# A change to a kernel

A Trainium2 kernel in Tile. Each change is traced through the code before it is run; then its result is given, and at the end why.

## The inputs

The reference program's inputs, by name, type and shape:

~~~text
L0_attn_x: float32 [4, 2048, 256]
L0_attn_qkv_w: float32 [256, 768]
L0_attn_qkv_b: float32 [768]
L0_attn_out_w: float32 [256, 256]
L0_attn_out_b: float32 [256]
L0_ffn_gate_w: float32 [16, 256]
L0_ffn_gate_bias: float32 [16]
L0_ffn_w1: float32 [16, 192, 256]
L0_ffn_w2: float32 [16, 256, 192]
L0_ffn_w3: float32 [16, 192, 256]
L0_ffn_ws1: float32 [192, 256]
L0_ffn_ws2: float32 [256, 192]
L0_ffn_ws3: float32 [192, 256]
L0_c: float32 [4, 256]
L0_wmod: float32 [256, 1536]
~~~

## The kernel

This version passes the check below. Parts that the changes do not touch are left out, as marked.

~~~python
from contextlib import ExitStack
import concourse.bass as bass
import concourse.tile as tile
from concourse import mybir
from concourse.masks import make_causal_mask, make_identity
from concourse._compat import with_exitstack
F32 = mybir.dt.float32
FR = mybir.dt.float32r
BF = mybir.dt.bfloat16
U32 = mybir.dt.uint32
I32 = mybir.dt.int32
AF = mybir.ActivationFunctionType
ALU = mybir.AluOpType
AX = mybir.AxisListType
P = 128
B, T, D = 4, 2048, 256
H, HD = 16, 16
NG = 4
BT = 512
NQ = T // BT
NB = B * NQ
E, I = 16, 192
EW = 2 * 2 * I + 2 * D
N = B * T
TT = 512
REG = N + TT
NT = (4 * N + E * (TT - 1)) // TT
ROW = D + 4 + 4 + 8
VG = 4 * (HD + 1) + 16
SCALE = HD**-0.5
EPS = 1e-5
NEG = -1e30
class Background:
    def __init__(self):
        self.queue = []
        self.bank = 0
        self.pulled = 0
    def add(self, gen):
        self.queue.append(gen)
        if len(self.queue) == 1:
            self.ready()
    def ready(self):
        if self.queue:
            self.bank = next(self.queue[0])
    def pull(self, n=1, banks=99):
        used = 0
        while n > 0 and self.queue and used + self.bank <= banks:
            used += self.bank
            n -= 1
            self.pulled += 1
            try:
                self.bank = next(self.queue[0])
            except StopIteration:
                self.queue.pop(0)
                self.bank = 0
                self.ready()
        return used
    def drain(self, to=0):
        while len(self.queue) > to:
            self.pull(1)
# ... lines 61 to 78 left out
):
    nc = tc.nc
    PSUM = bass.MemoryType.PSUM
    EN = mybir.EngineType
    const = ctx.enter_context(tc.tile_pool(name="const", bufs=1))
    dram = ctx.enter_context(tc.tile_pool(name="dram", bufs=1, space=bass.MemoryType.DRAM))
    ident = const.tile([P, P], F32, name="ident")
    make_identity(nc, ident)
    mhalf = const.tile([P, 4], F32, name="mhalf")
    nc.vector.memset(mhalf, -0.5)
    cT = const.tile([P, 2, B], F32, name="cT")
    nc.sync.dma_start(cT, c)
    gwT = const.tile([P, 2, E], F32, name="gwT")
    nc.sync.dma_start(gwT, gate_w)
    gbias = const.tile([P, E], F32, name="gbias")
    nc.sync.dma_start(gbias, gate_bias.partition_broadcast(P))
    bef = const.tile([P, E, E], F32, name="bef")
    nc.sync.dma_start(bef, before.partition_broadcast(P))
    sml = const.tile([P, 3, E], F32, name="sml")
    nc.sync.dma_start(sml, small.partition_broadcast(P))
    befb = const.tile([P, E, E], BF, name="befb")
    nc.vector.tensor_copy(befb, bef)
    iota, first, steps = (sml[:, k, :] for k in range(3))
    iota_p = const.tile([P, 1], F32, name="iota_p")
    nc.gpsimd.iota(iota_p, [[0, 1]], base=0, channel_multiplier=1, allow_small_or_imprecise_dtypes=True)
    earlier = const.tile([P, P], BF, name="earlier")
# ... lines 105 to 109 left out
    ones = const.tile([P, P], BF, name="ones")
    nc.vector.memset(ones, 1.0)
    xs = dram.tile([E * REG, ROW], F32, name="xs")
    yd = dram.tile([4 * N + NT * TT, D], F32, name="yd")
    aside = const.tile([P, TT // P], F32, name="aside")
# ... lines 115 to 118 left out
    four = const.tile([P, 4], F32, name="four")
# ... lines 120 to 122 left out
    with tc.tile_pool(name="zero", bufs=1) as zp:
        zeros = zp.tile([P, TT // P, ROW], F32, name="zeros")
# ... lines 125 to 131 left out
    mod = const.tile([P, 4, B], F32, name="mod")
    def gate(pool, g, name):
        sign = pool.tile(list(g.shape), F32, name=f"sign{name}")
        nc.vector.tensor_scalar(sign, g, 0.0, 2.0, ALU.is_ge, ALU.mult)
        nc.vector.tensor_scalar_add(sign, sign, -1.0)
        mag = pool.tile(list(g.shape), F32, name=f"mag{name}")
        nc.vector.tensor_scalar_mul(mag, g, -1.0)
        nc.vector.tensor_max(mag, mag, g)
        nc.vector.tensor_scalar_max(mag, mag, 0.25)
        nc.vector.tensor_mul(g, sign, mag)
    with tc.tile_pool(name="modw", bufs=1) as mw, tc.tile_pool(
        name="modp", bufs=1, space=PSUM
    ) as mp:
        wm = mw.tile([P, 2, 6 * D], F32, name="wm")
        nc.sync.dma_start(wm, wmod.rearrange("(k p) n -> p k n", p=P))
        sg = mw.tile([P, 2, B], F32, name="sg")
        nc.scalar.activation(sg, cT, AF.Sigmoid)
        nc.vector.tensor_mul(sg, sg, cT)
        pm = mp.tile([P, 4, B], F32, name="pm")
# ... lines 151 to 161 left out
        rows = mw.tile([B, 4, D], F32, name="rows")
        for m in range(4):
            pr = mp.tile([B, D], F32, name=f"pr{m}")
# ... lines 165 to 176 left out
        rowd = dram.tile([B, 4 * D], F32, name="rowd")
        nc.sync.dma_start(rowd, rows.rearrange("b m d -> b (m d)"))
    x1d = [dram.tile([P, 4 * D], F32, name=f"x1d{n}") for n in range(NB)]
    hTd = [dram.tile([P, 2 * BT], F32, name=f"hTd{n}") for n in range(NB)]
    rowx = const.tile([P, NB, 4, 4], U32, name="rowx")
    run = const.tile([P, E], F32, name="run")
    nc.vector.tensor_copy(run, first)
    between = const.tile([1, 1], F32, name="between")
    def normalise(xb, pools, xn=None):
        mv = pools.tile([P, 4, 2], F32, tag="mv", name="mv")
        for t in range(4):
            st = pools.tile([P, 6], F32, tag="bst", name="bst")
            nc.vector.bn_stats(st, xb[:, t, :])
            nc.vector.bn_aggr(mv[:, t, :], st)
        yield 0
        rs = pools.tile([P, 4], F32, tag="rs", name="rs")
        nc.vector.tensor_scalar_add(rs, mv[:, :, 1], EPS)
        nc.gpsimd.tensor_tensor(rs, rs, mhalf, ALU.pow)
        yield 0
        if xn is None:
            xn = pools.tile([P, 4, D], F32, tag="xn", name="xn", bufs=1)
        for t in range(4):
            nc.vector.tensor_scalar(
                xn[:, t, :], xb[:, t, :], mv[:, t, 0:1], rs[:, t : t + 1], ALU.subtract, ALU.mult
            )
        return xn
    def transposed(rows, to, pools, psum, tag, evict):
        hT = pools.tile([P, 2, BT], F32, tag=to, name=to, bufs=1)
        for k in range(2):
            if k:
                yield 1
            pt = psum.tile([P, BT], F32, tag=tag, name="pt")
            for t in range(4):
                nc.tensor.transpose(
                    pt[:, t * P : (t + 1) * P], rows[:, t, k * P : (k + 1) * P], ident
                )
            evict(hT[:, k, :], pt, k)
        return hT
    def route(lg, tp):
        sc = tp.tile([P, 4, E], F32, tag="sc", name="sc")
# ... lines 217 to 220 left out
        sb = tp.tile([P, 4, E], F32, tag="sb", name="sb")
        nc.vector.tensor_add(sb, sc, gbias.unsqueeze(1).to_broadcast([P, 4, E]))
        sg = sb.rearrange("p t (g e) -> p (t g) e", e=4)
        prs = tp.tile([P, 16, 6], F32, tag="prs", name="prs", bufs=1)
# ... lines 225 to 227 left out
        gs = tp.tile([P, 4, 4], F32, tag="gs", name="gs")
        nc.vector.tensor_reduce(gs.rearrange("p t g -> p (t g)"), prs, AX.X, ALU.max)
        yield 0
        def ranks(v, k, allowed):
# ... lines 232 to 235 left out
            gt = tp.tile(full, BF, tag=f"gt{k}", name=f"gt{k}", bufs=1)
            nc.vector.tensor_tensor(gt, other, own, ALU.is_gt)
            eq = tp.tile(full, BF, tag=f"eq{k}", name=f"eq{k}", bufs=1)
# ... lines 239 to 254 left out
            rk = tp.tile([P, 4, k], F32, tag=f"rk{k}", name=f"rk{k}")
# ... lines 256 to 258 left out
        am = tp.tile([P, 4, E], BF, tag="am", name="am")
# ... lines 260 to 269 left out
        ch = tp.tile([P, 4, E], F32, tag="ch", name="ch")
        nc.vector.scalar_tensor_tensor(ch, re, 4.0, am, ALU.is_lt, ALU.mult)
        w = tp.tile([P, 4, E], F32, tag="w", name="w")
        nc.vector.tensor_mul(w, ch, sc)
        den = tp.tile([P, 4], F32, tag="den", name="den")
        nc.vector.tensor_reduce(den, w, AX.X, ALU.add)
        nc.vector.tensor_scalar_add(den, den, 1e-20)
        nc.vector.reciprocal(den, den)
        nc.vector.tensor_mul(w, w, den.unsqueeze(2).to_broadcast([P, 4, E]))
        nc.vector.tensor_scalar_mul(w, w, 2.5)
        yield 0
        return re, ch, w
    modbs = [None]
    def send(n, xp, tp, psum, tag):
        yield 0
        row = xp.tile([P, 4, ROW], F32, tag="xs", name="row")
        xb = row[:, :, :D]
        nc.sync.dma_start(xb, x1d[n].rearrange("p (t d) -> p t d", d=D))
        for _ in range(3):
            yield 0
        if n % NQ == 0:
            modb = tp.tile([P, 2, D], F32, tag="modb", name="modb", bufs=1)
            nc.sync.dma_start(
                modb.rearrange("p m d -> p (m d)"), rowd[n // NQ, D : 3 * D].partition_broadcast(P)
            )
            modbs[0] = modb
        h = yield from normalise(xb, tp, xb)
        yield 0
        for m, op in ((1, ALU.mult), (0, ALU.add)):
            for t in (slice(0, 2), slice(2, 4)):
                nc.gpsimd.tensor_tensor(
                    h[:, t], h[:, t], modbs[0][:, m, :].unsqueeze(1).to_broadcast([P, 2, D]), op
                )
                yield 0
        yield 1
        def evict(to, pt, k):
            nc.scalar.copy(to, pt)
        hT = yield from transposed(h, "hT2", tp, psum, tag, evict)
        nc.sync.dma_start(hTd[n], hT.rearrange("p k t -> p (k t)"))
        yield 0
        yield 1
        lg = psum.tile([P, 4, E], F32, tag=tag, name="lg")
        for t in range(4):
            for k in range(2):
                nc.tensor.matmul(
                    lg[:, t, :],
                    lhsT=hT[:, k, t * P : (t + 1) * P],
# ... lines 317 to 321 left out
        chb = tp.tile([P, 4, E], BF, tag="chb", name="chb")
# ... lines 323 to 325 left out
        pk = psum.tile([P, 2, 4, E], F32, tag=tag, name="pk")
# ... lines 327 to 334 left out
        pos = tp.tile([P, 4, E], F32, tag="pos", name="pos")
# ... lines 336 to 339 left out
        sel = tp.tile(full, F32, tag="sel", name="sel", bufs=1)
# ... lines 341 to 349 left out
        for of, to in (
            (pos.unsqueeze(2).to_broadcast(full), None),
            (w.unsqueeze(2).to_broadcast(full), row[:, :, D + 4 : D + 8]),
            (iotas, row[:, :, D : D + 4]),
        ):
            each = tp.tile(full, F32, tag="each", name="each", bufs=1)
            nc.vector.tensor_mul(each, sel, of)
            if to is None:
                got = tp.tile([P, 4, 4], F32, tag="got", name="got", bufs=1)
# ... lines 359 to 379 left out
    qd = [dram.tile([2 * NG * P, BT], F32, name=f"qd{n}") for n in range(NB)]
    kd = [dram.tile([2 * NG * P, BT], F32, name=f"kd{n}") for n in range(NB)]
    vd = [dram.tile([P, NG, 4, VG], F32, name=f"vd{n}") for n in range(NB)]
    with ExitStack() as actx:
        acst = actx.enter_context(tc.tile_pool(name="acst", bufs=1))
        kvp = actx.enter_context(tc.tile_pool(name="kv", bufs=3))
        xp = actx.enter_context(tc.tile_pool(name="xa", bufs=1))
        tp = actx.enter_context(tc.tile_pool(name="ta", bufs=2))
        ep = actx.enter_context(tc.tile_pool(name="ea", bufs=5))
        psp = actx.enter_context(tc.tile_pool(name="ps", bufs=3, space=PSUM))
        pop = actx.enter_context(tc.tile_pool(name="po", bufs=1, space=PSUM))
        wps = actx.enter_context(tc.tile_pool(name="wps", bufs=1, space=PSUM))
        actx.enter_context(tc.manual_schedule(engines={EN.PE, EN.Activation, EN.DVE, EN.Pool}))
        idb = acst.tile([P, P], BF, name="idb")
        nc.vector.tensor_copy(idb, ident)
        mask = acst.tile([P, 4, P], BF, name="mask")
        make_causal_mask(nc, mask[:, 0, :], NEG)
        for t in range(1, 4):
            nc.vector.tensor_copy(mask[:, t, :], mask[:, 0, :])
        pick = acst.tile([P, P], FR, name="pick")
# ... lines 400 to 402 left out
        wqkv = acst.tile([P, 2, 3 * D], F32, name="wqkv")
        nc.sync.dma_start(wqkv, qkv_w.rearrange("(k p) n -> p k n", p=P))
        bqkv = acst.tile([P, 3 * D], F32, name="bqkv")
        nc.sync.dma_start(bqkv, qkv_b.partition_broadcast(P))
        wo = acst.tile([P, 2, D], F32, name="wo")
        nc.sync.dma_start(wo, out_w)
        ob = acst.tile([P, D], F32, name="ob")
        nc.sync.dma_start(ob, out_b.partition_broadcast(P))
        rp = acst.tile([P, T // P, 2, 2, HD // 2], F32, name="rp")
        nc.sync.dma_start(rp, rope)
        mparts, mbs = [], []
        for n in range(2):
            t_ = acst.tile([P, 4, 4, 2 + NQ], F32, name=f"mparts{n}")
            nc.gpsimd.memset(t_, NEG)
            mparts.append(t_)
            t_ = acst.tile([P, 4, P], FR, name=f"mb{n}")
            nc.gpsimd.memset(t_.bitcast(F32), 0.0)
            mbs.append(t_)
        va_new = acst.tile([P, NG, 4, VG], F32, name="va")
# ... lines 422 to 425 left out
        def prologue(n):
            b, qb = divmod(n, NQ)
            yield 0
            xb = xp.tile([P, 4, D], F32, tag="xp", name="xb")
            nc.sync.dma_start(xb, x[n * BT : (n + 1) * BT, :].rearrange("(t p) d -> p t d", p=P))
            for _ in range(3):
                yield 0
            xn = yield from normalise(xb, tp)
            yield 1
            def evict(to, pt, k):
                nc.scalar.activation(
                    to,
                    pt,
                    AF.Identity,
                    bias=mod[:, k, b : b + 1],
                    scale=mod[:, 2 + k, b : b + 1],
                )
            hT = yield from transposed(xn, "hT", tp, wps, "w", evict)
            high = tp.tile([P, 4, BT], FR, tag="high", name="high", bufs=1)
            low = tp.tile([P, 4, BT], FR, tag="low", name="low", bufs=1)
            rest = None
            def lower(cols, whole):
                nc.gpsimd.tensor_tensor(
                    low[:, :, cols], whole, high[:, :, cols].bitcast(F32), ALU.subtract
                )
            for t in range(4):
                lT = [hT[:, k, t * P : (t + 1) * P] for k in range(2)]
                yield 1
                pq = wps.tile([P, BT], F32, tag="w", name="pq")
                for k in range(2):
                    nc.tensor.matmul(
                        pq, lhsT=lT[k], rhs=wqkv[:, k, : 2 * D], start=(k == 0), stop=(k == 1)
                    )
                qk = tp.tile([P, 2 * D], F32, tag="qk", name="qk", bufs=1)
                nc.vector.tensor_add(qk, pq, bqkv[:, : 2 * D])
                yield 0
                if rest is not None:
                    lower(*rest)
                yield 1
                pv = wps.tile([P, D], F32, tag="w", name="pv")
                for k in range(2):
                    nc.tensor.matmul(
                        pv, lhsT=lT[k], rhs=wqkv[:, k, 2 * D :], start=(k == 0), stop=(k == 1)
                    )
# ... lines 470 to 477 left out
                for s in range(2):
                    yield 0
                    r_ = tp.tile(full, F32, tag=f"r{s}", name=f"r{s}", bufs=1)
# ... lines 481 to 492 left out
                pt = wps.tile([P, 4, P], F32, tag="w", name="ptq")
                for c_ in range(4):
                    nc.tensor.transpose(
                        pt[:, c_, :],
                        xr[:, 8 * c_ : 8 * c_ + 8, :].rearrange("p h d -> p (h d)"),
                        ident,
                    )
                cols = slice(t * P, (t + 1) * P)
                nc.scalar.copy(high[:, :, cols], pt)
                whole = tp.tile([P, 4, P], F32, tag="whole", name="whole", bufs=1)
                nc.scalar.copy(whole, pt)
                rest = (cols, whole)
            yield 0
            lower(*rest)
            for c_ in range(4):
                yield 0
                to = (qd, kd)[c_ // 2][n].rearrange("(h part d) t -> part h d t", part=4, d=HD)
                to = to[:, 8 * (c_ % 2) : 8 * (c_ % 2) + 8]
                for part in range(4):
                    of = (high, low, *((high, low) if c_ < 2 else (low, high)))[part]
                    nc.sync.dma_start(to[part], of[:, c_, :].bitcast(F32))
            nc.sync.dma_start(vd[n], va_new)
        qts, kts, vas = {}, {}, {}
        def pairs(rows, g):
            return rows[2 * g * P : (2 * g + 2) * P, :].rearrange("(q p) t -> p q t", p=P)
        def load(i):
            n, g = divmod(i, NG)
            b, qb = divmod(n, NQ)
            qt = kvp.tile([P, 2, BT], FR, tag="qt", name="qt")
            nc.sync.dma_start(qt.bitcast(F32), pairs(qd[n], g))
            kt = kvp.tile([P, 2, T], FR, tag="kt", name="kt")
            va = kvp.tile([P, T // P, VG], F32, tag="vg", name="vg")
            for kb in range(qb + 1):
                m = b * NQ + kb
                nc.sync.dma_start(
                    kt[:, :, kb * BT : (kb + 1) * BT].bitcast(F32), pairs(kd[m], g)
                )
                nc.sync.dma_start(va[:, 4 * kb : 4 * kb + 4, :], vd[m][:, g])
            qts[i], kts[i], vas[i] = qt, kt, va
        mts = {}
        def row_max(i):
            n, g = divmod(i, NG)
            qb = n % NQ
            qt, kt = qts[i], kts[i]
            parts = mparts[i % 2]
            for q in range(2):
                def scores(ps, t, key, width, to, start=True, stop=True):
                    for half in range(2):
                        rows = slice(64 * half, 64 * half + 64)
                        nc.tensor.matmul(
                            ps[:, half, to : to + width],
                            lhsT=qt[rows, q, t * P : (t + 1) * P],
                            rhs=kt[rows, q, key : key + width],
                            start=start,
                            stop=stop,
                            skip_group_check=True,
                        )
                def best(ps, to, width):
                    nc.vector.tensor_reduce(to, ps[:, :, :width], AX.X, ALU.max)
                mine = parts[:, 2 * q : 2 * q + 2]
                for kb in range(qb):
                    for t in range(4):
                        yield 0
                        ps = psp.tile([P, 2, BT], F32, tag="s", name="ps")
# ... lines 557 to 559 left out
                ps = psp.tile([P, 2, BT], F32, tag="s", name="ps")
# ... lines 561 to 577 left out
                for t in range(1, 4):
                    yield 0
                    ps = psp.tile([P, 2, BT], F32, tag="s", name="ps")
# ... lines 581 to 583 left out
            negm = tp.tile([P, 2, 2, 4], F32, tag="negm", name="negm")
            nc.vector.tensor_reduce(
                negm.rearrange("p q h t -> p (q h) t"),
                parts[:, :, :, : 2 + qb],
                AX.X,
                ALU.max,
                negate=True,
            )
            mb = mbs[i % 2].rearrange("p t (h q e) -> p q h t e", h=2, q=2)
            for q in range(2):
                nc.vector.tensor_copy(mb[:, q, :, :, 0], negm[:, q])
                nc.vector.tensor_sub(mb[:, q, :, :, 1], negm[:, q], mb[:, q, :, :, 0].bitcast(F32))
            yield 1
            pm = wps.tile([P, BT], F32, tag="w", name="pmx")
            for t in range(4):
                nc.tensor.transpose(
                    pm[:, t * P : (t + 1) * P], mbs[i % 2][:, t, :].bitcast(F32), ident
                )
            mt = tp.tile([P, BT], FR, tag="mt", name="mt")
            nc.scalar.copy(mt, pm)
            mts[i] = mt
        def max_pieces(i):
            return 8 * (i // NG % NQ + 1)
        atoks = {}
        def divided(i, osb):
            n, g = divmod(i, NG)
            yield 1
            if g == 0:
                while n and n - 1 not in turned:
                    ends.pull(1)
                atoks[n] = tp.tile([P, 4, D], F32, tag="atok", name="atok", bufs=1)
            pt = wps.tile([P, 4, P], F32, tag="w", name="pot")
            for t in range(4):
                nc.tensor.transpose(pt[:, t, :], osb[:, t * P : (t + 1) * P], ident)
            each = pt.rearrange("p t (j e) -> p t j e", e=32)
            rl = tp.tile([P, 4, 4], F32, tag="rl", name="rl")
            nc.vector.reciprocal(rl, each[:, :, :, 0])
            nc.vector.tensor_tensor(
                atoks[n][:, :, 64 * g : 64 * g + 64].rearrange("p t (j e) -> p t j e", e=HD),
                each[:, :, :, 1 : HD + 1],
                rl.unsqueeze(3).to_broadcast([P, 4, 4, HD]),
                ALU.mult,
            )
            if g == NG - 1:
                ends.add(finish(n))
        turned, gates = set(), {}
        def finish(n):
            b = n // NQ
            yield 0
            if n % NQ == 0:
                garow = tp.tile([P, 2 * H, 2, HD // 2], F32, tag="r1", name="garow", bufs=1)
                garow = garow.rearrange("p h a e -> p (h a e)")[:, :D]
                nc.sync.dma_start(garow, rowd[b, :D].partition_broadcast(P))
                wog = tp.tile([P, 2, D], F32, tag="wog", name="wog", bufs=1)
                nc.gpsimd.tensor_tensor(
                    wog, wo, garow.unsqueeze(1).to_broadcast([P, 2, D]), ALU.mult
                )
                obg = tp.tile([P, D], F32, tag="obg", name="obg", bufs=1)
                nc.gpsimd.tensor_tensor(obg, ob, garow, ALU.mult)
                gates[0] = (wog, obg)
            wog, obg = gates[0]
            xb = xp.tile([P, 4, D], F32, tag="xf", name="xb")
            nc.sync.dma_start(xb, x[n * BT : (n + 1) * BT, :].rearrange("(t p) d -> p t d", p=P))
            yield 1
            def evict(to, pt, k):
                nc.scalar.copy(to, pt)
            aT = yield from transposed(atoks.pop(n), "aT", tp, wps, "w", evict)
            turned.add(n)
            halves = (slice(0, 2), slice(2, 4))
            for t in halves:
                yield 0
                nc.gpsimd.tensor_tensor(
                    xb[:, t], xb[:, t], obg.unsqueeze(1).to_broadcast([P, 2, D]), ALU.add
                )
            for t2 in range(2):
                yield 1
                ps = wps.tile([P, 2, D], F32, tag="w", name="pj")
                for t in range(2):
                    at = (2 * t2 + t) * P
                    for k in range(2):
                        nc.tensor.matmul(
                            ps[:, t, :],
                            lhsT=aT[:, k, at : at + P],
                            rhs=wog[:, k, :],
                            start=(k == 0),
                            stop=(k == 1),
                        )
                nc.vector.tensor_add(xb[:, halves[t2]], xb[:, halves[t2]], ps)
            nc.sync.dma_start(x1d[n], xb.rearrange("p t d -> p (t d)"))
            after.add(send(n, xp, tp, wps, "w"))
        ahead, maxes, over = Background(), Background(), Background()
        ends, after = Background(), Background()
        ahead.add(prologue(0))
        ahead.drain()
        PIECES = ahead.pulled
        ahead.pulled = 0
        load(0)
        load(1)
        maxes.add(row_max(0))
        maxes.drain()
        for n in range(1, NB):
            ahead.add(prologue(n))
        marks = [(0, 0), (8, 1), (30, 2), (70, 3), (126, 4.7), (160, 6), (320, 10), (480, 14), (540, 15)]
        def due(at):
            for (a0, v0), (a1, v1) in zip(marks, marks[1:]):
                if at <= a1:
                    return int(-(-PIECES * (v0 + (v1 - v0) * (at - a0) / (a1 - a0)) // 1))
            return PIECES * marks[-1][1]
        def weigh(step):
            i, k_, nkt, off, es, va, po = step
            if po is None:
                po = pop.tile([P, BT], F32, tag="po", name="po")
            for j in range(4):
                nc.tensor.matmul(
                    po[32 * j : 32 * j + 32, off:],
                    lhsT=va[:, k_, j * (HD + 1) : j * (HD + 1) + 32],
                    rhs=es[j // 2][:, j % 2, off:],
                    start=(k_ == 0),
                    stop=(k_ == nkt - 1),
                )
            if k_ == nkt - 1:
                osb = tp.tile([P, BT], F32, tag="osb", name="osb", bufs=1)
                nc.scalar.copy(osb, po)
                over.add(divided(i, osb))
            return po
        at = owed = 0
        for i in range(NB * NG):
            n, g = divmod(i, NG)
            b, qb = divmod(n, NQ)
            nkt = 4 * (qb + 1)
            if i + 2 < NB * NG:
                m = (i + 2) // NG
                ahead.pull(m * PIECES - ahead.pulled)
                load(i + 2)
            offs = [max(0, k_ - 4 * qb) * P for k_ in range(nkt)]
            share = [2.0 - off / BT for off in offs[: nkt - 2]]
            left = max_pieces(i + 1) if i + 1 < NB * NG else 0
            if left:
                maxes.add(row_max(i + 1))
            drawn = 0
            def draw(upto):
                nonlocal drawn
                want = min(left, -(-left * upto // sum(share)))
                maxes.pull(int(want - drawn))
                drawn = max(drawn, int(want))
            qt, kt, va, mt = qts.pop(i), kts.pop(i), vas.pop(i), mts.pop(i)
            po = held = None
            for k_, off in enumerate(offs):
                width = BT - off
                es = [ep.tile([P, 2, BT], F32, tag="e", name="e") for q in range(2)]
                sts = [psp.tile([P, 2, BT], F32, tag="s", name="st") for q in range(2)]
                for q in range(2):
                    for h_ in range(2):
                        rows = slice(64 * h_ + 32 * q, 64 * h_ + 32 * q + 32)
                        nc.tensor.matmul(
                            sts[q][:, h_, off:], lhsT=pick[rows, :], rhs=mt[rows, off:],
                            start=True, stop=False,
                        )
# ... lines 742 to 751 left out
                for q in range(2):
                    nc.scalar.activation(
                        es[q][:, :, off:], sts[q][:, :, off:], AF.Exp, scale=SCALE
                    )
                    if k_ >= 4 * qb:
                        nc.gpsimd.affine_select(
                            out=es[q][:, :, off : off + P],
                            in_=es[q][:, :, off : off + P],
                            compare_op=ALU.is_ge,
                            fill=0.0,
# ... lines 762 to 765 left out
                draw(sum(share[:k_]) + (share[k_] / 2 if k_ < nkt - 2 else 0))
                if held is not None:
                    po = weigh(held)
                draw(sum(share[: k_ + 1]))
                held = (i, k_, nkt, off, es, va, po)
                at += 1
                if k_ == nkt - 2:
                    maxes.pull(1)
                if k_ == nkt - 1:
                    maxes.drain()
                    weigh(held)
                    continue
                banks = 1
                banks -= over.pull(1, banks)
                banks -= ends.pull(2, banks)
                behind = due(at) - ahead.pulled
                banks -= ahead.pull(behind, banks + (behind > 4))
                owed = min(owed + 1.4, 4) if after.queue else 0
                had = after.pulled
                after.pull(int(owed), max(banks, 0))
                owed -= after.pulled - had
        for rest in (over, ends, after):
            rest.drain()
    wp = ctx.enter_context(tc.tile_pool(name="wexp", bufs=4))
    xp = ctx.enter_context(tc.tile_pool(name="xm", bufs=3))
    tp = ctx.enter_context(tc.tile_pool(name="tm", bufs=2))
    hp = ctx.enter_context(tc.tile_pool(name="hm", bufs=3))
    gup = ctx.enter_context(tc.tile_pool(name="gu", bufs=4, space=PSUM))
    yps = ctx.enter_context(tc.tile_pool(name="yps", bufs=1, space=PSUM))
    tps = ctx.enter_context(tc.tile_pool(name="tps", bufs=1, space=PSUM))
    def small_tile(name, shape):
        return tp.tile(shape, F32, name=name, bufs=1)
# ... lines 798 to 816 left out
    at = small_tile("at", [P, 1])
# ... lines 818 to 833 left out
    tabi = tp.tile([P, 3], I32, name="tabi", bufs=1)
    nc.vector.tensor_copy(tabi, tab)
    tabd = dram.tile([P, 3], I32, name="tabd")
    nc.sync.dma_start(tabd, tabi)
    table = tp.tile([P, P, 3], I32, name="table", bufs=1)
# ... lines 839 to 841 left out
    whose = tp.tile([P, P], F32, name="whose", bufs=1)
    nc.vector.tensor_copy(whose, table[:, :, 2])
    wts_, xts, xTs = {}, {}, {}
    issued = []
    def entry(i, k, high):
        with ExitStack() as s_:
            if issued:
                s_.enter_context(tc.issue_after(issued[-1].ins))
            return nc.sync.value_load(
                table[0:1, i, k : k + 1], min_val=0, max_val=high
            )
    def load(i):
        e = entry(i, 0, E - 1)
        wt = wp.tile([P, EW], F32, tag="wt", name="wt")
        nc.sync.dma_start(wt, w_all[bass.ds(e, 1), :, :].rearrange("o p n -> (o p) n"))
        r = entry(i, 1, E * REG - TT)
        xt = xp.tile([P, TT // P, ROW], F32, tag="xt", name="xt", bufs=5)
        d_ = nc.sync.dma_start(
            xt.rearrange("p t d -> p (t d)"),
            xs[bass.ds(r, TT), :].rearrange("(p t) d -> p (t d)", p=P),
        )
        issued.append(d_)
        wts_[i], xts[i] = wt, xt
    def turn(i):
        xt = xts[i]
        xT = tp.tile([P, 2, TT], F32, tag="xT", name="xT")
        for k in range(2):
            pt = tps.tile([P, TT], F32, tag=f"t{k}", name="ptx")
# ... lines 870 to 878 left out
    def gate_up(wt, xT, cols):
        ps = gup.tile([P, TT], F32, tag="gu", name="gu")
        for k in range(2):
            nc.tensor.matmul(
                ps,
                lhsT=wt[:, k * 2 * I + cols : k * 2 * I + cols + P],
                rhs=xT[:, k, :],
                start=(k == 0),
                stop=(k == 1),
            )
        return ps
    def silu_mul(to, g, u):
        nc.scalar.activation(to, g, AF.Sigmoid)
        nc.vector.tensor_mul(to, to, g)
        nc.vector.tensor_mul(to, to, u)
    def inner_a(wt, xT):
        g, u = gate_up(wt, xT, 0), gate_up(wt, xT, P)
        ha = hp.tile([P, TT], F32, tag="ha", name="ha")
        silu_mul(ha, g, u)
        return ha
    def inner_b(wt, xT):
        gu = gate_up(wt, xT, 2 * P)
        hb = hp.tile([P, TT // 2], F32, tag="hb", name="hb")
        for half in range(2):
            cols = slice(half * TT // 2, (half + 1) * TT // 2)
            silu_mul(hb[64 * half : 64 * half + 64, :], gu[:64, cols], gu[64:, cols])
        return hb
    def outer(wt, ha, hb):
        pss = [yps.tile([P, 2, D], F32, tag=f"y{half}", name=f"y{half}") for half in range(2)]
        for half in range(2):
# ... lines 909 to 930 left out
    def give(i, ha, hb):
# ... lines 932 to 934 left out
        for k, of in enumerate(
            (xt[:, :, D + 4 : D + 8], iota[:, 1:5].unsqueeze(1).to_broadcast(full))
        ):
            each = tp.tile(full, F32, tag=f"is{k}", name=f"is{k}")
# ... lines 939 to 941 left out
            got = tp.tile([P, TT // P], F32, tag=f"of{k}", name=f"of{k}")
            nc.vector.tensor_reduce(got, each, AX.X, ALU.add)
            picked.append(got)
        w, slot = picked
        to = tp.tile([P, TT // P], U32, tag="to", name="to")
        there = tp.tile([P, TT // P], F32, tag="there", name="there")
# ... lines 948 to 953 left out
        yt = hp.tile([P, TT // P, D], F32, tag="yt", name="yt")
# ... lines 955 to 972 left out
    held = None
# ... lines 974 to 988 left out
    wsh = wp.tile([P, EW], F32, tag="wt", name="wsh")
    nc.sync.dma_start(wsh, w_all[E])
    for n in range(NB):
        if n % NQ == 0:
            gb = tp.tile([P, D], F32, tag="gb", name="gb")
            nc.sync.dma_start(gb, rowd[n // NQ, 3 * D :].partition_broadcast(P))
        hT = xp.tile([P, 2, BT], F32, tag="hTs", name="hTs")
        nc.sync.dma_start(hT.rearrange("p k t -> p (k t)"), hTd[n])
        xb = xp.tile([P, 4, D], F32, tag="xb", name="xm")
        nc.sync.dma_start(xb.rearrange("p t d -> p (t d)"), x1d[n])
        yg = xp.tile([P, 4, 4, D], F32, tag="yg", name="yg")
# ... lines 1000 to 1006 left out
        acc = tp.tile([P, 4, D], F32, tag="acc", name="acc")
        nc.gpsimd.tensor_tensor(acc, yg[:, :, 0], yg[:, :, 1], ALU.add)
        for half in range(2):
# ... lines 1010 to 1014 left out
def _rope():
    import numpy as np
    inv = np.float32(1.0) / np.float32(10000.0) ** (
        np.arange(0, HD, 2, dtype=np.float32) / np.float32(HD)
    )
    freqs = np.arange(T, dtype=np.float32)[:, None] * inv[None, :]
    both = np.concatenate([np.sin(freqs), np.cos(freqs)], axis=-1)
    sin, cos = both[:, ::2], both[:, 1::2]
    tab = np.stack([np.stack([cos, sin], 1), np.stack([-sin, cos], 1)], 1)
    return np.ascontiguousarray(tab.reshape(T // P, P, 2, 2, HD // 2).transpose(1, 0, 2, 3, 4))
def kernel(**inputs):
# ... lines 1026 to 1029 left out
    def rows_on_partitions(a):
        return a.reshape(-1, P, a.shape[-1]).transpose(1, 0, 2)
    def packed(w1, w3, w2):
        w1, w3 = rows_on_partitions(w1.T), rows_on_partitions(w3.T)
        w2 = np.concatenate([w2.T, w2.T[P:]])
        up = np.concatenate([w1[..., :P], w3[..., :P], w1[..., P:], w3[..., P:]], axis=2)
        return np.concatenate(
            [up.reshape(P, -1), rows_on_partitions(w2).reshape(P, -1)], axis=1
        )
    experts = [packed(*(v[f"ffn_w{i}"][e] for i in (1, 3, 2))) for e in range(E)]
    experts.append(packed(*(v[f"ffn_ws{i}"] for i in (1, 3, 2))))
    before = np.tril(np.ones((E, E), np.float32), -1)
# ... lines 1042 to 1060 left out
    args = [
        nc.dram_tensor(k, a.shape, mybir.dt.from_np(a.dtype), kind="ExternalInput").ap()
        for k, a in arrays.items()
    ]
    args.append(nc.dram_tensor("out", (B * T, D), F32, kind="ExternalOutput").ap())
# ... lines 1066 to 1070 left out
~~~

## The check

Each version is built for the chip and then run in the instruction-level simulator with its race detector on. The run must end, and the outputs must be finite and agree with the reference within bounds. A version can fail by a data race, a semaphore race, a deadlock, NaN or inf, wrong values, a read of memory that it has not written, or a refusal by the build. The simulator fills memory that was never written with NaN and refuses most reads of bytes that still belong to an earlier tile. Tile gives a tile its slot at its first write; tiles of one tag take their slots in the order in which the code first writes them, while other ready work may be reordered; a deadlock over slots is found when the kernel is built.

## Change 1, to the kernel above

~~~diff
--- before.py
+++ after.py
@@ -17,6 +17,7 @@
 H, HD = 16, 16
 NG = 4
 BT = 512
+HB = BT // 2
 NQ = T // BT
 NB = B * NQ
 E, I = 16, 192
@@ -182,7 +183,7 @@
     run = const.tile([P, E], F32, name="run")
     nc.vector.tensor_copy(run, first)
     between = const.tile([1, 1], F32, name="between")
-    def normalise(xb, pools, xn=None):
+    def normalise(xb, pools, xn):
         mv = pools.tile([P, 4, 2], F32, tag="mv", name="mv")
         for t in range(4):
             st = pools.tile([P, 6], F32, tag="bst", name="bst")
@@ -193,8 +194,6 @@
         nc.vector.tensor_scalar_add(rs, mv[:, :, 1], EPS)
         nc.gpsimd.tensor_tensor(rs, rs, mhalf, ALU.pow)
         yield 0
-        if xn is None:
-            xn = pools.tile([P, 4, D], F32, tag="xn", name="xn", bufs=1)
         for t in range(4):
             nc.vector.tensor_scalar(
                 xn[:, t, :], xb[:, t, :], mv[:, t, 0:1], rs[:, t : t + 1], ALU.subtract, ALU.mult
@@ -279,7 +278,7 @@
         nc.vector.tensor_scalar_mul(w, w, 2.5)
         yield 0
         return re, ch, w
-    modbs = [None]
+    modbs = [None, None]
     def send(n, xp, tp, psum, tag):
         yield 0
         row = xp.tile([P, 4, ROW], F32, tag="xs", name="row")
@@ -287,7 +286,8 @@
         nc.sync.dma_start(xb, x1d[n].rearrange("p (t d) -> p t d", d=D))
         for _ in range(3):
             yield 0
-        if n % NQ == 0:
+        if modbs[1] != n // NQ:
+            modbs[1] = n // NQ
             modb = tp.tile([P, 2, D], F32, tag="modb", name="modb", bufs=1)
             nc.sync.dma_start(
                 modb.rearrange("p m d -> p (m d)"), rowd[n // NQ, D : 3 * D].partition_broadcast(P)
@@ -304,7 +304,7 @@
         yield 1
         def evict(to, pt, k):
             nc.scalar.copy(to, pt)
-        hT = yield from transposed(h, "hT2", tp, psum, tag, evict)
+        hT = yield from transposed(h, "aT", tp, psum, tag, evict)
         nc.sync.dma_start(hTd[n], hT.rearrange("p k t -> p (k t)"))
         yield 0
         yield 1
@@ -430,7 +430,7 @@
             nc.sync.dma_start(xb, x[n * BT : (n + 1) * BT, :].rearrange("(t p) d -> p t d", p=P))
             for _ in range(3):
                 yield 0
-            xn = yield from normalise(xb, tp)
+            xn = yield from normalise(xb, tp, xb)
             yield 1
             def evict(to, pt, k):
                 nc.scalar.activation(
@@ -441,13 +441,20 @@
                     scale=mod[:, 2 + k, b : b + 1],
                 )
             hT = yield from transposed(xn, "hT", tp, wps, "w", evict)
-            high = tp.tile([P, 4, BT], FR, tag="high", name="high", bufs=1)
-            low = tp.tile([P, 4, BT], FR, tag="low", name="low", bufs=1)
             rest = None
-            def lower(cols, whole):
+            def lower(cols, whole, high, low):
                 nc.gpsimd.tensor_tensor(
                     low[:, :, cols], whole, high[:, :, cols].bitcast(F32), ALU.subtract
                 )
+            def store(half, high, low):
+                for c_ in range(4):
+                    to = (qd, kd)[c_ // 2][n].rearrange("(h part d) t -> part h d t", part=4, d=HD)
+                    to = to[:, 8 * (c_ % 2) : 8 * (c_ % 2) + 8]
+                    for part in range(4):
+                        of = (high, low, *((high, low) if c_ < 2 else (low, high)))[part]
+                        nc.sync.dma_start(
+                            to[part][:, :, half * HB : (half + 1) * HB], of[:, c_, :].bitcast(F32)
+                        )
             for t in range(4):
                 lT = [hT[:, k, t * P : (t + 1) * P] for k in range(2)]
                 yield 1
@@ -461,6 +468,8 @@
                 yield 0
                 if rest is not None:
                     lower(*rest)
+                    if t == 2:
+                        store(0, *rest[2:])
                 yield 1
                 pv = wps.tile([P, D], F32, tag="w", name="pv")
                 for k in range(2):
@@ -497,29 +506,32 @@
                         xr[:, 8 * c_ : 8 * c_ + 8, :].rearrange("p h d -> p (h d)"),
                         ident,
                     )
-                cols = slice(t * P, (t + 1) * P)
+                if t % 2 == 0:
+                    high = tp.tile([P, 4, HB], FR, tag="high", name="high", bufs=1)
+                    low = tp.tile([P, 4, HB], FR, tag="low", name="low", bufs=1)
+                cols = slice(t % 2 * P, (t % 2 + 1) * P)
                 nc.scalar.copy(high[:, :, cols], pt)
                 whole = tp.tile([P, 4, P], F32, tag="whole", name="whole", bufs=1)
                 nc.scalar.copy(whole, pt)
-                rest = (cols, whole)
+                rest = (cols, whole, high, low)
             yield 0
             lower(*rest)
-            for c_ in range(4):
-                yield 0
-                to = (qd, kd)[c_ // 2][n].rearrange("(h part d) t -> part h d t", part=4, d=HD)
-                to = to[:, 8 * (c_ % 2) : 8 * (c_ % 2) + 8]
-                for part in range(4):
-                    of = (high, low, *((high, low) if c_ < 2 else (low, high)))[part]
-                    nc.sync.dma_start(to[part], of[:, c_, :].bitcast(F32))
+            yield 0
+            store(1, *rest[2:])
             nc.sync.dma_start(vd[n], va_new)
         qts, kts, vas = {}, {}, {}
+        units = [[(n, g)] for n in range(NQ) for g in range(NG)]
+        for n in range(NQ, NB, NQ):
+            for pair in ((1, 2), (0, 3)):
+                units += [[(n + k, g) for k in pair] for g in range(NG)]
         def pairs(rows, g):
             return rows[2 * g * P : (2 * g + 2) * P, :].rearrange("(q p) t -> p q t", p=P)
-        def load(i):
-            n, g = divmod(i, NG)
+        def load(u):
+            qt = kvp.tile([P, 2, 2, BT], FR, tag="qt", name="qt")
+            for k, (n, g) in enumerate(units[u]):
+                nc.sync.dma_start(qt[:, k].bitcast(F32), pairs(qd[n], g))
+                qts[n, g] = qt[:, k]
             b, qb = divmod(n, NQ)
-            qt = kvp.tile([P, 2, BT], FR, tag="qt", name="qt")
-            nc.sync.dma_start(qt.bitcast(F32), pairs(qd[n], g))
             kt = kvp.tile([P, 2, T], FR, tag="kt", name="kt")
             va = kvp.tile([P, T // P, VG], F32, tag="vg", name="vg")
             for kb in range(qb + 1):
@@ -528,13 +540,15 @@
                     kt[:, :, kb * BT : (kb + 1) * BT].bitcast(F32), pairs(kd[m], g)
                 )
                 nc.sync.dma_start(va[:, 4 * kb : 4 * kb + 4, :], vd[m][:, g])
-            qts[i], kts[i], vas[i] = qt, kt, va
-        mts = {}
-        def row_max(i):
-            n, g = divmod(i, NG)
+            for n, g in units[u]:
+                kts[n, g], vas[n, g] = kt, va
+        mts, turns = {}, []
+        def row_max(n, g):
             qb = n % NQ
-            qt, kt = qts[i], kts[i]
-            parts = mparts[i % 2]
+            qt, kt = qts[n, g], kts[n, g]
+            turn_ = len(turns) % 2
+            turns.append((n, g))
+            parts = mparts[turn_]
             for q in range(2):
                 def scores(ps, t, key, width, to, start=True, stop=True):
                     for half in range(2):
@@ -589,29 +603,29 @@
                 ALU.max,
                 negate=True,
             )
-            mb = mbs[i % 2].rearrange("p t (h q e) -> p q h t e", h=2, q=2)
+            mb = mbs[turn_].rearrange("p t (h q e) -> p q h t e", h=2, q=2)
             for q in range(2):
                 nc.vector.tensor_copy(mb[:, q, :, :, 0], negm[:, q])
                 nc.vector.tensor_sub(mb[:, q, :, :, 1], negm[:, q], mb[:, q, :, :, 0].bitcast(F32))
+            after_max.add(max_rows(n, g, mbs[turn_]))
+        def max_rows(n, g, mb):
+            yield 0
             yield 1
             pm = wps.tile([P, BT], F32, tag="w", name="pmx")
             for t in range(4):
-                nc.tensor.transpose(
-                    pm[:, t * P : (t + 1) * P], mbs[i % 2][:, t, :].bitcast(F32), ident
-                )
-            mt = tp.tile([P, BT], FR, tag="mt", name="mt")
+                nc.tensor.transpose(pm[:, t * P : (t + 1) * P], mb[:, t, :].bitcast(F32), ident)
+            mt = tp.tile([P, BT], FR, tag="mt", name="mt", bufs=3)
             nc.scalar.copy(mt, pm)
-            mts[i] = mt
-        def max_pieces(i):
-            return 8 * (i // NG % NQ + 1)
+            mts[n, g] = mt
+        def max_pieces(unit):
+            return sum(8 * (n % NQ + 1) + 1 for n, g in unit)
         atoks = {}
-        def divided(i, osb):
-            n, g = divmod(i, NG)
+        def divided(n, g, osb):
             yield 1
             if g == 0:
-                while n and n - 1 not in turned:
+                while len(atoks) > 1:
                     ends.pull(1)
-                atoks[n] = tp.tile([P, 4, D], F32, tag="atok", name="atok", bufs=1)
+                atoks[n] = tp.tile([P, 4, D], F32, tag="atok", name="atok")
             pt = wps.tile([P, 4, P], F32, tag="w", name="pot")
             for t in range(4):
                 nc.tensor.transpose(pt[:, t, :], osb[:, t * P : (t + 1) * P], ident)
@@ -626,11 +640,12 @@
             )
             if g == NG - 1:
                 ends.add(finish(n))
-        turned, gates = set(), {}
+        gates = {}
         def finish(n):
             b = n // NQ
             yield 0
-            if n % NQ == 0:
+            if gates.get("batch") != b:
+                gates["batch"] = b
                 garow = tp.tile([P, 2 * H, 2, HD // 2], F32, tag="r1", name="garow", bufs=1)
                 garow = garow.rearrange("p h a e -> p (h a e)")[:, :D]
                 nc.sync.dma_start(garow, rowd[b, :D].partition_broadcast(P))
@@ -640,15 +655,15 @@
                 )
                 obg = tp.tile([P, D], F32, tag="obg", name="obg", bufs=1)
                 nc.gpsimd.tensor_tensor(obg, ob, garow, ALU.mult)
-                gates[0] = (wog, obg)
-            wog, obg = gates[0]
+                gates["rows"] = (wog, obg)
+            wog, obg = gates["rows"]
             xb = xp.tile([P, 4, D], F32, tag="xf", name="xb")
             nc.sync.dma_start(xb, x[n * BT : (n + 1) * BT, :].rearrange("(t p) d -> p t d", p=P))
             yield 1
             def evict(to, pt, k):
                 nc.scalar.copy(to, pt)
-            aT = yield from transposed(atoks.pop(n), "aT", tp, wps, "w", evict)
-            turned.add(n)
+            aT = yield from transposed(atoks[n], "aT", tp, wps, "w", evict)
+            atoks.pop(n)
             halves = (slice(0, 2), slice(2, 4))
             for t in halves:
                 yield 0
@@ -671,28 +686,45 @@
                 nc.vector.tensor_add(xb[:, halves[t2]], xb[:, halves[t2]], ps)
             nc.sync.dma_start(x1d[n], xb.rearrange("p t d -> p (t d)"))
             after.add(send(n, xp, tp, wps, "w"))
-        ahead, maxes, over = Background(), Background(), Background()
-        ends, after = Background(), Background()
+        ahead, maxes, after_max = Background(), Background(), Background()
+        over, ends, after = Background(), Background(), Background()
         ahead.add(prologue(0))
         ahead.drain()
         PIECES = ahead.pulled
         ahead.pulled = 0
         load(0)
         load(1)
-        maxes.add(row_max(0))
+        maxes.add(row_max(*units[0][0]))
         maxes.drain()
-        for n in range(1, NB):
+        after_max.drain()
+        for n in range(1, NQ):
             ahead.add(prologue(n))
-        marks = [(0, 0), (8, 1), (30, 2), (70, 3), (126, 4.7), (160, 6), (320, 10), (480, 14), (540, 15)]
+        for n in range(NQ, NB, NQ):
+            for k in (1, 2, 0, 3):
+                ahead.add(prologue(n + k))
+        need, starts = [], [0]
+        order = [n for n in range(1, NQ)]
+        order += [n + k for n in range(NQ, NB, NQ) for k in (1, 2, 0, 3)]
+        for u, unit in enumerate(units):
+            b, qb = divmod(unit[-1][0], NQ)
+            blocks = [b * NQ + k for k in range(qb + 1)]
+            need.append(max([order.index(n) + 1 for n in blocks if n] + [0]))
+            starts.append(starts[-1] + sum(4 * (n % NQ + 1) for n, g in unit))
+        marks = [(0, 0)]
+        for u in range(len(units)):
+            step = starts[u - 1] - (starts[u - 1] - starts[u - 2]) // 3 if u > 1 else 0
+            if need[u] > marks[-1][1]:
+                marks.append((step, need[u]))
         def due(at):
             for (a0, v0), (a1, v1) in zip(marks, marks[1:]):
                 if at <= a1:
                     return int(-(-PIECES * (v0 + (v1 - v0) * (at - a0) / (a1 - a0)) // 1))
             return PIECES * marks[-1][1]
         def weigh(step):
-            i, k_, nkt, off, es, va, po = step
-            if po is None:
-                po = pop.tile([P, BT], F32, tag="po", name="po")
+            n, g, k_, nkt, off, es, va = step
+            if k_ == 0:
+                pos_[0] = pop.tile([P, BT], F32, tag="po", name="po")
+            po = pos_[0]
             for j in range(4):
                 nc.tensor.matmul(
                     po[32 * j : 32 * j + 32, off:],
@@ -704,32 +736,37 @@
             if k_ == nkt - 1:
                 osb = tp.tile([P, BT], F32, tag="osb", name="osb", bufs=1)
                 nc.scalar.copy(osb, po)
-                over.add(divided(i, osb))
-            return po
+                over.add(divided(n, g, osb))
+        pos_ = [None]
         at = owed = 0
-        for i in range(NB * NG):
-            n, g = divmod(i, NG)
-            b, qb = divmod(n, NQ)
-            nkt = 4 * (qb + 1)
-            if i + 2 < NB * NG:
-                m = (i + 2) // NG
-                ahead.pull(m * PIECES - ahead.pulled)
-                load(i + 2)
-            offs = [max(0, k_ - 4 * qb) * P for k_ in range(nkt)]
-            share = [2.0 - off / BT for off in offs[: nkt - 2]]
-            left = max_pieces(i + 1) if i + 1 < NB * NG else 0
-            if left:
-                maxes.add(row_max(i + 1))
+        held = None
+        for u, unit in enumerate(units):
+            steps_ = []
+            for n, g in unit:
+                first_ = 4 * (n % NQ)
+                steps_ += [
+                    (n, g, k_, first_ + 4, max(0, k_ - first_) * P) for k_ in range(first_ + 4)
+                ]
+            share = [2.0 - st_[4] / BT for st_ in steps_[: len(steps_) - 2]]
+            left = 0
+            if u + 1 < len(units):
+                left = max_pieces(units[u + 1])
+                for n, g in units[u + 1]:
+                    maxes.add(row_max(n, g))
             drawn = 0
             def draw(upto):
                 nonlocal drawn
                 want = min(left, -(-left * upto // sum(share)))
                 maxes.pull(int(want - drawn))
                 drawn = max(drawn, int(want))
-            qt, kt, va, mt = qts.pop(i), kts.pop(i), vas.pop(i), mts.pop(i)
-            po = held = None
-            for k_, off in enumerate(offs):
-                width = BT - off
+            for s_, (n, g, k_, nkt, off) in enumerate(steps_):
+                if k_ == 0:
+                    while (n, g) not in mts:
+                        after_max.pull(1)
+                    qt, kt, va, mt = (of.pop((n, g)) for of in (qts, kts, vas, mts))
+                if s_ == len(steps_) - len(steps_) // 3 and u + 2 < len(units):
+                    ahead.pull(need[u + 2] * PIECES - ahead.pulled)
+                    load(u + 2)
                 es = [ep.tile([P, 2, BT], F32, tag="e", name="e") for q in range(2)]
                 sts = [psp.tile([P, 2, BT], F32, tag="s", name="st") for q in range(2)]
                 for q in range(2):
@@ -753,7 +790,7 @@
                     nc.scalar.activation(
                         es[q][:, :, off:], sts[q][:, :, off:], AF.Exp, scale=SCALE
                     )
-                    if k_ >= 4 * qb:
+                    if k_ >= nkt - 4:
                         nc.gpsimd.affine_select(
                             out=es[q][:, :, off : off + P],
                             in_=es[q][:, :, off : off + P],
@@ -763,20 +800,15 @@
                             pattern=[[0, 2], [1, P]],
                             channel_multiplier=-1,
                         )
-                draw(sum(share[:k_]) + (share[k_] / 2 if k_ < nkt - 2 else 0))
+                draw(sum(share[:s_]) + (share[s_] / 2 if s_ < len(share) else 0))
                 if held is not None:
-                    po = weigh(held)
-                draw(sum(share[: k_ + 1]))
-                held = (i, k_, nkt, off, es, va, po)
+                    weigh(held)
+                draw(sum(share[: s_ + 1]))
+                held = (n, g, k_, nkt, off, es, va)
                 at += 1
-                if k_ == nkt - 2:
-                    maxes.pull(1)
-                if k_ == nkt - 1:
-                    maxes.drain()
-                    weigh(held)
-                    continue
                 banks = 1
                 banks -= over.pull(1, banks)
+                banks -= after_max.pull(1, banks)
                 banks -= ends.pull(2, banks)
                 behind = due(at) - ahead.pulled
                 banks -= ahead.pull(behind, banks + (behind > 4))
@@ -784,6 +816,8 @@
                 had = after.pulled
                 after.pull(int(owed), max(banks, 0))
                 owed -= after.pulled - had
+            maxes.drain()
+        weigh(held)
         for rest in (over, ends, after):
             rest.drain()
     wp = ctx.enter_context(tc.tile_pool(name="wexp", bufs=4))
~~~

### Trace

1. Hunks in order.
- `HB = BT // 2` is new.
- `normalise` requires `xn`; tag "xn" goes.
- `modbs` gains a batch number.
- `send` transposes into tag "aT" instead of "hT2".
- `prologue` normalises in place; "high"/"low" shrink to HB, allocated twice per block; `store` replaces the last loop.
- `units` pairs blocks (1,2) and (0,3) of batches 1 to 3; `load` fills "qt" [P,2,2,BT].
- `row_max` splits off `max_rows` on queue `after_max`; "mt" gets bufs=3.
- "atok" takes two bufs; `finish` keys gates by batch and pops `atoks` after the transpose.
- `marks`, `need` and `starts` are computed; `weigh` uses `pos_`; the step loop runs over units, with `held` crossing them.

2. "high"/"low" with bufs=1. Does the second half's first write precede the first half's last read? `lower` for t=1 and `store(0, ...)` run in t=2 before its `nc.scalar.copy(high...)`. The later write waits on DMAs already issued. `to[part]` at columns half*256..+256 covers all 512. This closes.

3. In-place `xn`: `tensor_scalar` reads and writes the same `xb[:, t, :]` elementwise, and `send` already used that form. `bn_stats` precedes it in DVE order. Closed by `normalise(xb, tp, xb)`.

4. Loads: unit 16 is [(5,g),(6,g)]. After the inner loop, (n,g) is the last pair member, so qb=2 and blocks 4,5,6 are loaded. `need[16]` is 6, as `order` is 1,2,3,5,6,4,7. The pull to `need[u + 2] * PIECES` precedes `load(u + 2)`. The kv slot of u-1 was last read by `weigh(held)` at step 0 of u, before `load(u + 2)`. No fault.

5. "mt" and `mbs`: the queue order of `max_rows` matches that of `row_max`, and `while (n, g) not in mts` forces completion. `mbs` alternates with `turn_`. No missing writer is visible.

6. "aT", bufs=1, now shared by `finish` (queue `ends`) and `send` (queue `after`). `transposed` writes half k=0, yields, then writes k=1. In `send` the last read is the `lg` matmul, two pieces after k=1. Question: can `finish`'s first write of "aT" be coded while a `send` stands between k=0 and `lg`? The engines PE, Activation, DVE and Pool are under `manual_schedule`, so they keep code order. If so, `finish`'s `nc.scalar.copy` waits for release of `send`'s hT. That release needs `lg` matmuls whose k=1 input is copied by a later Activation instruction.

7. The other direction first. Once `finish` has done k=0, does `send` get a bank before `pj` ends? Each step has banks=1, and `ends` draws before `after`. Its pieces are k0(1); k1(1), half0(0); half1(0), pj0(1); pj1(1). In each step either `ends` takes the bank or `over`/`after_max` already has. `send`'s k0 costs 1, so it is shut out.

8. Now `send` first. Pair (5,6): step 8 of unit 19 codes `divided(5,3)`, and step 12 at best ends `finish(5)` and adds `send(5)`. Pieces before `send`'s k0 are the yields 1 + 3 + 2 + 1 + 4, that is 11 zero-cost pulls and then the cost-1 one. With owed += 1.4 the pulls from step 12 are 1,1,2,1,2,1,1,2 = 11 at step 19. Step 20 (step 0 of the next unit) gives its bank to `divided(6,3)`, and step 21 gives it to `finish(6)`'s k0. So `send(5)` has not touched "aT", and this pair is safe.

9. Pair (4,7), unit 23, 4 + 16 steps, at = 300 to 320. The last weigh of (4,3) falls at s=4, where `divided` takes the bank and adds `finish(4)`; its opening piece runs free. At s=5 comes k0. At s=6 come k1 and half0.

10. `after_max` in that unit. Unit 24 is [(9,0),(10,0)], with left = 17 + 25 = 42. The shares are 6.5 for the four steps of (4,3), then 2 each for s=4 to 16 and 1.75 for s=17, total 34.25. Part of `row_max` is left out; as `max_pieces` counts, 8(qb+1) + 1 pulls per member are taken as completing it, 17 and 25. Pull 17 needs upto above 16·34.25/42 = 13.05, reached in s=7 (13.5). Pull 42 needs upto above 33.4, reached in s=17 (34.25). `max_rows` spends a free piece first, so its bank pieces come at s=8 and s=18.

11. Hence s=7: `ends` takes half1 and pj0. s=8: the bank goes to `after_max`; `ends.pull(2, 0)` takes nothing. s=9: pj1, and `after.add(send(4))`. With `after` otherwise empty, pulls from s=9 are 1,1,2,1,2,1,1,2, giving 11 at s=16 at the earliest. So `send`'s k0 comes at s=17 at the earliest; at s=18 the bank belongs to `after_max`.

12. s=17 and s=19 are the only free banks left. At s=20 `weigh(held)` for (7,3) adds `divided(7,3)`, which takes the bank and adds `finish(7)`. At s=21 `ends` precedes `after`, so `finish(7)` codes its k0. `send(4)` needs three banks (k0, k1, lg) and has at most two.

13. Could it be that `send` gets none, which would be safe? `ahead` goes before `after`. Its marks run (294,10) to (374,11), one prologue in 80 steps. With about 34 pieces (prologue partly left out), due moves 0.425 piece per step, and cost-1 pieces are not adjacent in the t loop. At s=17 one delayed piece may take the bank; at s=19 the next is a zero piece, leaving the bank for `send`'s k0. Either way k0 lands at s=17 or 19, with `lg` uncoded. Were `after_max` one step off, k0, k1 and lg at s=16, 18, 19 would require `ahead` to stay away from all three.

14. Resulting Activation order: `send(4)` k0 copy into "aT", then `finish(7)` k0 copy into a new "aT" tile. The one slot is freed only after `send(4)`'s k1 copy and `lg` matmuls, which stand later in Activation and PE order. This is a cycle, and nothing like `while len(atoks) > 1` guards it. Batch 2, pair (8,11), repeats the same arithmetic 160 steps on. In batch 3 no next unit draws `after_max`, so k0, k1, lg fit at s=16 to 18.

15. Remaining places: `modbs[1] != n // NQ` follows send order 5,6,4,7, batch by batch; `gates["batch"]` does likewise. `pos_` is set at k_=0 after the preceding block's osb copy. "atok" with two bufs is bounded by the while loop. No competing fault appears.

16. The slot cycle over "aT" is found while building, before any value is computed. It rests on the step counts of left-out parts, but the window is narrow for escape and is met in two batches. The forecast is a deadlock.

Verdict before the run: it deadlocks (chance of passing: 13 in 100).

### Result

The version deadlocked.

~~~text
DeadlockException: Deadlock detected!
Tile modb_16882 (needed by I-16883, InstDMACopy from kernel.py::292) is waiting for a slot of tag 'modb' (without tag= or offset=, a tile's tag is its name) of pool 'ta' (bufs=1); all of that tag's slots are held by modb_10338.
Tile xb_16609 (needed by I-16610, InstDMACopy from kernel.py::661) is waiting for a slot of tag 'xf' of pool 'xa' (bufs=1); all of that tag's slots are held by xb_13906.
Tile xb_17138 (needed by I-17139, InstDMACopy from kernel.py::430) is waiting for a slot of tag 'xp' of pool 'xa' (bufs=1); all of that tag's slots are held by xb_16030.
Tile qt_15198 (needed by I-15199, InstDMACopy from kernel.py::532) is waiting for a slot of tag 'qt' (without tag= or offset=, a tile's tag is its name) of pool 'kv' (bufs=3); all of that tag's slots are held by qt_12841, qt_13663, qt_14412.
Tile kt_15201 (needed by I-15203, InstDMACopy from kernel.py::539) is waiting for a slot of tag 'kt' (without tag= or offset=, a tile's tag is its name) of pool 'kv' (bufs=3); all of that tag's slots are held by kt_12844, kt_13666, kt_14415.
Tile vg_15202 (needed by I-15204, InstDMACopy from kernel.py::542) is waiting for a slot of tag 'vg' (without tag= or offset=, a tile's tag is its name) of pool 'kv' (bufs=3); all of that tag's slots are held by vg_12845, vg_13667, vg_14416.
Tile aT_13943 (needed by I-13949, InstTensorCopy from kernel.py::664) is waiting for a slot of tag 'aT' (without tag= or offset=, a tile's tag is its name) of pool 'ta' (bufs=1); all of that tag's slots are held by aT_13859.
Tile pt_13980 (needed by I-13981, InstMatmult from kernel.py::209) is waiting for a slot of tag 'w' of pool 'wps' (bufs=1); all of that tag's slots are held by pt_13944.
If the tiles on a line above must be live at the same time, raise bufs= for their tag or give some of them another tag.
  line 1100, in kernel: with tile.TileContext(nc) as tc:
~~~

## Trying a fix

Step 14 found it: aT_13943, written by the copy at kernel.py::664 in `finish`, waits for the only "aT" slot, held by aT_13859, which is `send`'s. A repair must let `send` reach its `lg` matmuls first; a guard costs no SBUF, unlike restoring "hT2".

~~~diff
--- before.py
+++ after.py
@@ -212,5 +212,7 @@
             evict(hT[:, k, :], pt, k)
         return hT
+    turning = []
     def route(lg, tp):
+        turning.clear()
         sc = tp.tile([P, 4, E], F32, tag="sc", name="sc")
         nc.scalar.activation(sc, lg, AF.Exp, scale=-1.0)
@@ -305,4 +307,5 @@
         def evict(to, pt, k):
             nc.scalar.copy(to, pt)
+        turning.append(n)
         hT = yield from transposed(h, "aT", tp, psum, tag, evict)
         nc.sync.dma_start(hTd[n], hT.rearrange("p k t -> p (k t)"))
@@ -663,4 +666,6 @@
             def evict(to, pt, k):
                 nc.scalar.copy(to, pt)
+            while turning:
+                after.pull(1)
             aT = yield from transposed(atoks[n], "aT", tp, wps, "w", evict)
             atoks.pop(n)
~~~

`finish` now codes `send`'s k=1 copy and `lg` matmuls before its own first "aT" write, also during the final drains; `route` clears the mark once those matmuls are coded. The reverse order stays shut out by the bank count. No tile is added. The risks are that `route` is called elsewhere in left-out lines, and that the deadlock hid a second fault in the new unit order, such as the tag "r1" shared by `garow` and `prologue`. A pass is more likely than not. Chance of passing: 77 in 100.

The patched version passed the check.

The pass bears out the "aT" cycle and the guard, which cures it by adding order only while a `send` is half done; the version was not run on a chip. It gives up the one-bank limit there. "A repair must" is too strong: a second slot would also serve, if room were made for it in SBUF. Where `turning` is cleared rests on the left-out call of `route`. The reverse order has no guard, only the bank count; `send` could wait likewise.

## Why change 1 failed

The deciding rule comes from the check's description and the code: tiles of one tag take their slots in the order in which the code first writes them, while `manual_schedule` keeps PE, Activation, DVE and Pool in code order. One slot therefore cannot serve a second generator's first write that is coded inside the first one's open span, if an access still needed to close that span stands later in the same engine's order. Before the change, the separate tag "hT2" kept `send` and `finish` apart, however their pieces were interleaved.

On a chip. The build stops while the instructions are being ordered, so no program exists and nothing reaches a chip.

The trace in hindsight. Steps 10 to 12 and 14 decided it. These numbers recount correctly: 11 free `send` pieces, share total 34.25, 42 pulls, marks (294,10) and (374,11), and pulls 17 and 42 at s=7 and s=17. Some details differ. The pull list in steps 8 and 11 is exact arithmetic: in floating point `owed` is just under 2 at the fifth step, so the pulls are 1,1,2,1,1,2,1,2, and the sum is still 11. Step 13 ends with k0 at s=16 if `after_max` were one step off; with its first bank one or two steps earlier, at s=7 or s=6, pj1 still falls at s=9, so k0 could not come before s=17.

Step 10 takes the piece count of `row_max` from `max_pieces`, and step 13 guesses about 34 pieces for `prologue`; both rest on left-out lines. So does step 13's claim that cost-1 pieces are not adjacent in the `t` loop: a left-out `yield 1` just before `ptq` would stand next to the `yield 1` before the next `pq`. The deadlock, and the pass of the patched version, whose guard acts only on a half-done `send`, settle step 13's doubt whether one is caught in that state. That the pair is `send(4)` and `finish(7)` stays likely: the message names no block. The repeat in batch 2 was not observed by itself.

To carry over. When two generators that yield between writing and last reading a tile come to share a one-slot tag, check whether the pull order can code one's first write inside the other's open span, with the engines held in code order.
